# Moving the last batch's key preparation from the prologue into the first trip of the pair loop, on the scalar, vector and tensor engines

A Trainium2 kernel in raw Bass, reviewed for correctness before it was run.

## The reference

~~~python
import numpy as np
import jax
import jax.numpy as jnp
def _softmax(x, axis=-1):
    return jax.nn.softmax(x, axis=axis)
def _gelu(x):
    return jax.nn.gelu(x, approximate=True)
def _silu(x):
    return jax.nn.silu(x)
def _sigmoid(x):
    return jax.nn.sigmoid(x)
def _layernorm(x, axis=-1, eps=1e-05):
    m = jnp.mean(x, axis=axis, keepdims=True)
    v = jnp.var(x, axis=axis, keepdims=True)
    return (x - m) / jnp.sqrt(v + eps)
def _scatter_add(tgt, idx, src, axis=0):
    return tgt.at[idx].add(src)
def _segment_sum(src, seg, n):
    return jax.ops.segment_sum(src, seg, n)
kernel_name = 'mk_flamingo_gated_d1_seqx_r8_5d5a45'
def setup_inputs(seed: int=0):
    np.random.seed(seed)
    _w = jnp.asarray
    def _rec_inputs():
        import jax
        import jax.numpy as jnp
        _rk = jax.random.key(seed)
        x = -0.0002928 + 1 * jax.random.normal(jax.random.fold_in(_rk, 1), (4, 256, 256), jnp.float32)
        _lenS = 256 - jax.random.randint(jax.random.fold_in(_rk, 7), (4,), 0, max(1, 256 // 4) + 1, jnp.int32)
        _lenS2 = 256 - jax.random.randint(jax.random.fold_in(_rk, 8), (4,), 0, max(1, 256 // 4) + 1, jnp.int32)
        _ctx_512P = jax.random.normal(jax.random.fold_in(_rk, 11), (4, 16, 64), jnp.float32)
        _ctx_512c = jax.random.dirichlet(jax.random.fold_in(_rk, 511), 0.3 * jnp.ones((16,), jnp.float32), (4, 256))
        _ctx_512t = jnp.einsum('bsk,bkd->bsd', _ctx_512c, _ctx_512P)
        _ctx_512t = _ctx_512t * jax.lax.rsqrt(jnp.mean(jnp.square(_ctx_512t)) + 1e-12) * 0.953939
        ctx_512 = 0.000227908 + 0.99994 * (_ctx_512t + 0.3 * jax.random.normal(jax.random.fold_in(_rk, 611), (4, 256, 64), jnp.float32))
        _g = jax.random.normal(jax.random.fold_in(_rk, 9001), (2, 1), jnp.float32)
        _g = jnp.sign(_g) * jnp.maximum(jnp.abs(_g), 1.0) + (_g == 0) * 1.0
        g_xattn = _g[0]
        g_ffn = _g[1]
        return (x, ctx_512, g_xattn, g_ffn)
    x, ctx_512, g_xattn, g_ffn = _rec_inputs()
    def _L0_xattn_setup():
        import jax, jax.numpy as jnp
        import numpy as np
        B, S, L = (2, 128, 128)
        DIM_Q, H, K, D_C, D_CQ, R = (256, 16, 128, 64, 192, 64)
        def _rope_tables(seq_len, dim, dtype):
            inv_freq = 1.0 / 10000.0 ** (jnp.arange(0, dim, 2, dtype=dtype) / dim)
            t = jnp.arange(seq_len, dtype=dtype)
            freqs = t[:, None] * inv_freq[None, :]
            sin = jnp.repeat(jnp.sin(freqs), 2, axis=-1)
            cos = jnp.repeat(jnp.cos(freqs), 2, axis=-1)
            return (sin, cos)
        def _rotate_half(x):
            h = x.shape[-1] // 2
            return jnp.concatenate([-x[..., h:], x[..., :h]], axis=-1)
        key = jax.random.key(seed)
        ks = jax.random.split(key, 8)
        s_in = 1.0 / np.sqrt(DIM_Q)
        s_k = 1.0 / np.sqrt(K)
        s_cq = 1.0 / np.sqrt(D_CQ)
        s_c = 1.0 / np.sqrt(D_C)
        return {'hidden_q': jax.random.normal(ks[0], (B, S, DIM_Q), jnp.float32), 'kv_c': jax.random.normal(ks[1], (B, L, D_C), jnp.float32), 'Wq': jax.random.normal(ks[2], (H * K, DIM_Q), jnp.float32) * s_in, 'w_kc_q': jax.random.normal(ks[3], (H, K, D_CQ), jnp.float32) * s_k, 'w_kc_kv': jax.random.normal(ks[4], (H, K, D_C), jnp.float32) * s_k, 'W_qr': jax.random.normal(ks[5], (H, D_CQ, R), jnp.float32) * s_cq / np.sqrt(R), 'W_kr': jax.random.normal(ks[6], (H, D_C, R), jnp.float32) * s_c, 'Wo': jax.random.normal(ks[7], (DIM_Q, H * K), jnp.float32) * s_k}
    _L0_xattn_all = _L0_xattn_setup()
    _L0_xattn_in = {k: v for k, v in _L0_xattn_all.items() if k in ('Wq', 'w_kc_q', 'w_kc_kv', 'W_qr', 'W_kr', 'Wo')}
    del _L0_xattn_all
    def _L0_ffn_setup():
        import jax, jax.numpy as jnp
        import numpy as np
        key = jax.random.key(seed)
        k1, k2, k3, k4 = jax.random.split(key, 4)
        B, S, D_IN, D_OUT = (4, 512, 256, 256)
        x = jax.random.normal(k1, (B, S, D_IN), dtype=jnp.float32)
        weight = jax.random.normal(k2, (D_OUT, D_IN), dtype=jnp.float32) * 0.02
        scale_weight = jax.random.uniform(k3, (D_OUT,), dtype=jnp.float32, minval=0.5, maxval=1.5)
        bias = jax.random.normal(k4, (D_OUT,), dtype=jnp.float32) * 0.02
        return {'x': x, 'weight': weight, 'scale_weight': scale_weight, 'bias': bias}
    _L0_ffn_all = _L0_ffn_setup()
    _L0_ffn_in = {k: v for k, v in _L0_ffn_all.items() if k in ('weight', 'scale_weight', 'bias')}
    del _L0_ffn_all
    return {'x': x, 'ctx_512': ctx_512, 'g_xattn': g_xattn, 'g_ffn': g_ffn, 'L0_xattn_Wq': _L0_xattn_in['Wq'], 'L0_xattn_w_kc_q': _L0_xattn_in['w_kc_q'], 'L0_xattn_w_kc_kv': _L0_xattn_in['w_kc_kv'], 'L0_xattn_W_qr': _L0_xattn_in['W_qr'], 'L0_xattn_W_kr': _L0_xattn_in['W_kr'], 'L0_xattn_Wo': _L0_xattn_in['Wo'], 'L0_ffn_weight': _L0_ffn_in['weight'], 'L0_ffn_scale_weight': _L0_ffn_in['scale_weight'], 'L0_ffn_bias': _L0_ffn_in['bias']}
def reference(x, ctx_512, g_xattn, g_ffn, L0_xattn_Wq, L0_xattn_w_kc_q, L0_xattn_w_kc_kv, L0_xattn_W_qr, L0_xattn_W_kr, L0_xattn_Wo, L0_ffn_weight, L0_ffn_scale_weight, L0_ffn_bias):
    import jax
    import jax.numpy as jnp
    def _L0_xattn_ref(hidden_q, kv_c, Wq, w_kc_q, w_kc_kv, W_qr, W_kr, Wo):
        import jax, jax.numpy as jnp
        import numpy as np
        B, S, L = (2, 128, 128)
        DIM_Q, H, K, D_C, D_CQ, R = (256, 16, 128, 64, 192, 64)
        def _rope_tables(seq_len, dim, dtype):
            inv_freq = 1.0 / 10000.0 ** (jnp.arange(0, dim, 2, dtype=dtype) / dim)
            t = jnp.arange(seq_len, dtype=dtype)
            freqs = t[:, None] * inv_freq[None, :]
            sin = jnp.repeat(jnp.sin(freqs), 2, axis=-1)
            cos = jnp.repeat(jnp.cos(freqs), 2, axis=-1)
            return (sin, cos)
        def _rotate_half(x):
            h = x.shape[-1] // 2
            return jnp.concatenate([-x[..., h:], x[..., :h]], axis=-1)
        b, s, _ = hidden_q.shape
        l = kv_c.shape[1]
        q_hk = (hidden_q @ Wq.T).reshape(b, s, H, K)
        q_big = jnp.einsum('bshk,hkq->bshq', q_hk, w_kc_q)
        sin, cos = _rope_tables(l, D_C, kv_c.dtype)
        kv_rope = kv_c * cos[None] + _rotate_half(kv_c) * sin[None]
        q_r = jnp.einsum('bshq,hqr->bhsr', q_big, W_qr)
        k_r = jnp.einsum('bld,hdr->bhlr', kv_rope, W_kr)
        scores = jnp.einsum('bhsr,bhlr->bhsl', q_r, k_r)
        attn = jax.nn.softmax(scores, axis=-1)
        ctx_c = jnp.einsum('bhsl,bld->bhsd', attn, kv_rope)
        ctx_lat = jnp.einsum('bhsd,hkd->bshk', ctx_c, w_kc_kv)
        out = ctx_lat.reshape(b, s, H * K) @ Wo.T
        return out
    def _L0_ffn_ref(x, weight, scale_weight, bias):
        import jax, jax.numpy as jnp
        import numpy as np
        w = weight * scale_weight[:, None]
        out = jnp.einsum('bsi,oi->bso', x, w) + bias
        return out
    x = x + jnp.tanh(g_xattn[0]) * _L0_xattn_ref(_layernorm(x, axis=-1), ctx_512, L0_xattn_Wq, L0_xattn_w_kc_q, L0_xattn_w_kc_kv, L0_xattn_W_qr, L0_xattn_W_kr, L0_xattn_Wo)
    x = x + jnp.tanh(g_ffn[0]) * _L0_ffn_ref(_layernorm(x, axis=-1), L0_ffn_weight, L0_ffn_scale_weight, L0_ffn_bias)
    return x
_drawn_inputs = setup_inputs
def setup_inputs(seed=0):
    import zlib
    import numpy as np
    out = dict(_drawn_inputs(seed))
    spreads = {}
    factors = {'L0_ffn_bias': 4.489}
    for name, (base, spread) in spreads.items():
        noise = np.random.default_rng([zlib.crc32(name.encode()), seed]).standard_normal(out[name].shape)
        drawn = base * np.exp(spread * noise) if base else spread * noise
        out[name] = jnp.asarray(drawn.astype(out[name].dtype))
    for name, factor in factors.items():
        out[name] = (out[name] * factor).astype(out[name].dtype)
    return out
~~~

## The kernel before

This version passed the check below.

Parts that the change does not touch are left out, as marked.

~~~python
from contextlib import ExitStack
import concourse.bass as bass
from concourse import mybir
P = 128
F32 = mybir.dt.float32
F32R = mybir.dt.float32r
F16 = mybir.dt.float16
ACT = mybir.ActivationFunctionType
ALU = mybir.AluOpType
AX_X = mybir.AxisListType.X
RMAX = bass.bass_isa.ReduceOp.max
B, S, DM = 4, 256, 256
H, K, DC, DQ, R = 16, 128, 64, 192, 64
T = B * S
NT = T // P
NP = H // 2
STEPS = NP * B
IC = DM // P
SC = S // P
QC = 96
EPS = 1e-5
V_TOP = 1024.0
TINY = 1e-20
def flamingo_kernel(nc, x, kv_rope, identities, w_f1, w_q, w_kr, w_o,
                    w_ffn, rows_o, gates, out):
    ctx = ExitStack()
    with ctx:
        def sb(name, shape, dt=F32):
            return ctx.enter_context(nc.sbuf_tensor(name, shape, dt))
        def pb(name, shape):
            return ctx.enter_context(nc.psum_tensor(name, shape, F32))
        def sem(name):
            return ctx.enter_context(nc.semaphore(name))
# ... lines 34 to 101 left out
        def ps_o(t):
            return (ps_c if t > 0 and t % 2 == 0 else ps_a)[:, 0:DM]
        def ps_ct(t):
            return (ps_t[:, 0] if t % 2 else ps_s[:]).rearrange("p j n -> p (j n)")
# ... lines 106 to 127 left out
        dve = sem("dve")
        xn_set, xtlo_set, klo_set, vinv_set, v_set, mlo_set, nlo_set = (sem(n) for n in (
            "xn_set", "xtlo_set", "klo_set", "vinv_set", "v_set", "mlo_set", "nlo_set"))
        max_set, qlo_set, plo_set, cx_set = (sem(n) for n in ("max_set", "qlo_set", "plo_set", "cx_set"))
        vmax_set, const_set, ctlo_set, x1_set, xn2_set, y_set = (sem(n) for n in (
            "vmax_set", "const_set", "ctlo_set", "x1_set", "xn2_set", "y_set"))
# ... lines 134 to 139 left out
        def wait(eng, s, n):
            if not isinstance(n, int) or n > 0:
                eng.wait_ge(s, n)
        def pairs(eng, step):
# ... lines 144 to 147 left out
            step(NP - 1)
        def is_at_most(p, last):
            return p <= last if isinstance(p, int) else True
        def ps_b(b):
            return ps_t[:, b // 2, b % 2, :]
        LN_GROUPS = (range(0, 2), range(2, 4), range(4, NT))
        def rows_first(p, b):
            return b != 1 and is_at_most(p, NP - 3 if b == 3 else NP - 2)
        block = ctx.enter_context(nc.Block())
        @block.sync
        def _(sp):
# ... lines 159 to 191 left out
            def step(p):
                for b in range(B):
                    looks_1 = is_at_most(p, NP - 2) or b + 1 < B
                    if looks_1:
                        put_maxima(p + (b + 1) // B, (b + 1) % B)
                    if is_at_most(p, NP - 2) or b + 3 < B:
                        copy_queries(p + (b + 3) // B, (b + 3) % B)
                    if b == 0 and is_at_most(p, NP - 3):
                        reload(wkr[:], w_kr[p + 2], f3_done, p + 2, wkr_in)
                    if b == 1 and is_at_most(p, NP - 2):
                        reload(wo[:], w_o[p + 1], nf_done, p + 1, wo_in)
                    if b == 2 and is_at_most(p, NP - 4):
                        reload(f1w[:], w_f1[p + 3], f1_done, p + 3, f1w_in)
                    if b == 3 and is_at_most(p, NP - 4):
                        reload(wq[:], w_q[p + 3], f2_done, p + 3, wq_in)
            step(0)
# ... lines 208 to 244 left out
        def _(act):
# ... lines 246 to 254 left out
                                     ACT.Copy).then_inc(mhi_set, 1)
            def fold_n(p):
                wait(act, nf_done, p + 1)
                nc.scalar.activation(n_hi[:, p, :], ps_f[:, 0:DM], ACT.Copy).then_inc(nhi_set, 1)
            def queries_high(p, b):
                wait(act, q_done, 4 * p + b + 1)
                wait(act, st_done, 4 * p + b - 3)
                for h in range(2):
                    ins = nc.scalar.activation(q_hl[0:DC, b, h, :],
                                               ps_a[DC * h:DC * h + DC, 0:S], ACT.Copy)
                ins.then_inc(qhi_set, 1)
            def maxima_row(p, b):
                wait(act, mt_done, 4 * p + b + 1)
                nc.scalar.activation(mxt[:, b, :], ps_s[0:4, 0, 0:P], ACT.Copy).then_inc(mxt_set, 1)
            def exps(p, b):
                g = 4 * p + b
                scores_t = ps_t[:, b % 2, :, :].rearrange("p j n -> p (j n)")
                wait(act, st_done, g + 1)
                wait(act, plo_set, g - 1)
                nc.scalar.activation(p_f32[:, b % 2, :], scores_t, ACT.Exp).then_inc(p32_set, 1)
                if b == 1:
                    fold_n(p)
                if b == 2 and is_at_most(p, NP - 3):
                    fold_g(p + 2)
                if b == 3 and is_at_most(p, NP - 3):
                    fold_mt(p + 2)
                if isinstance(p, int) and p == NP - 1 and b + 2 < B:
                    maxima_row(p, b + 2)
                wait(act, pv_done, g - 3)
                nc.scalar.activation(p_hi[:, b].rearrange("p j h s -> p (j h s)"), scores_t,
                                     ACT.Exp).then_inc(phi_set, 1)
            def context_high(t):
                act.wait_ge(ctt_done, t + 1)
                if t >= 2:
                    act.wait_ge(o_done, t - 1)
                nc.scalar.activation(ct_hi[:, t % 2].rearrange("p a b -> p (a b)"),
                                     ps_ct(t), ACT.Copy).then_inc(cthi_set, 1)
            def deviation(i):
                act.wait_ge(var_set, i + 1)
                group = slice(LN_GROUPS[i].start, LN_GROUPS[i].stop)
                nc.scalar.activation(std[:, group], mv[:, group, 1], ACT.Sqrt, bias=eps[:, 0:1]).then_inc(std_set, 1)
            def normalise(t):
                act.wait_ge(offset_set, 1)
                nc.scalar.activation(xn[:, t, :], x_sb[:, t, :], ACT.Identity, bias=offset[:, t:t + 1],
                                     scale=rstd[:, t:t + 1]).then_inc(xna_set, 1)
            def turned_high(b):
                act.wait_ge(xt_done, b + 1)
                nc.scalar.activation(xt_hi[:, :, b * S:(b + 1) * S], ps_b(b).rearrange("p (c n) -> p c n", c=IC),
                                     ACT.Copy).then_inc(xthi_set, 1)
            def keys_high(b):
                act.wait_ge(k_done, b + 1)
                nc.scalar.activation(k_hi[:, b * S:(b + 1) * S], ps_b(b)[:, 0:S], ACT.Copy).then_inc(khi_set, 1)
            act.wait_ge(eps_set, 1)
            nc.scalar.activation(warm[:], eps[:], ACT.Sqrt)
            deviation(0)
            fold_g(0)
            deviation(1)
            turned_high(0)
            fold_mt(0)
            turned_high(1)
            fold_m(0)
            keys_high(0)
            queries_high(0, 0)
            deviation(2)
            keys_high(1)
            fold_g(1)
            nc.scalar.activation(warm[:], eps[:], ACT.Tanh)
            normalise(4)
            normalise(5)
            queries_high(0, 1)
            turned_high(2)
            fold_mt(1)
            maxima_row(0, 0)
            normalise(6)
            normalise(7)
            queries_high(0, 2)
            turned_high(3)
            act.wait_ge(gate_in, 16)
            nc.scalar.activation(tanhs[:], gate[:], ACT.Tanh).then_inc(tanh_set, 1)
            keys_high(2)
            keys_high(3)
            def step(p):
                for b in range(B):
                    looks_1 = is_at_most(p, NP - 2) or b + 1 < B
                    if looks_1 and not (isinstance(p, int) and p == NP - 1 and b >= 1):
                        maxima_row(p + (b + 1) // B, (b + 1) % B)
                    if is_at_most(p, NP - 2) or b + 3 < B:
                        queries_high(p + (b + 3) // B, (b + 3) % B)
                    if b == 0 and is_at_most(p, NP - 2):
                        fold_m(p + 1)
                    if isinstance(p, int) and p == 0 and b == 0:
                        act.wait_ge(vinv_set, 1)
                        nc.scalar.activation(v_hi[:, :, 0:DC], ps_c[:].rearrange("p (t d) -> p t d", t=NT),
                                             ACT.Copy, scale=vscale[:, 0:1]).then_inc(vhi_set, 1)
                    if isinstance(p, int) and p == NP - 1 and b == B - 1:
                        context_high(0)
                    exps(p, b)
                    if isinstance(p, int) and p == NP - 2 and b == 2:
                        act.wait_ge(tanh_set, 1)
                        act.wait_ge(scaled_set, 1)
                        nc.scalar.activation(wffn_hi[:], wffn[:], ACT.Copy, scale=tanhs[:, 1:2]).then_inc(whi_set, 1)
            pairs(act, step)
            def normed_copy(t):
                act.wait_ge(xt2_done, t + 1)
                if t >= 2:
                    act.wait_ge(ffn_done, t - 1)
                nc.scalar.activation(xt2_hi[:, t % 2].rearrange("p c n -> p (c n)"), ps_x2, ACT.Copy).then_inc(xt2hi_set, 1)
            nc.scalar.activation(warm[:], eps[:], ACT.Sqrt)
            context_high(1)
            nc.scalar.activation(gbias[:], rowo[:, 1, :], ACT.Copy, scale=tanhs[:, 1:2]).then_inc(const_set, 1)
            for t in range(NT):
                if t >= 1:
                    normed_copy(t - 1)
                act.wait_ge(var2_set, t + 1)
                nc.scalar.activation(sd2[:, t % 2:t % 2 + 1], mv2[:, t % 2, 1:2], ACT.Sqrt,
                                     bias=eps[:, 0:1]).then_inc(std2_set, 1)
                if t + 2 < NT:
                    context_high(t + 2)
            normed_copy(NT - 1)
        @block.vector
        def _(v):
            chain = [0]
            def link(ins):
                chain[0] += 1
                ins.then_inc(dve, 1)
                v.wait_ge(dve, chain[0])
            def split_low(out_, whole, high, done):
                nc.vector.tensor_tensor(out_, whole, high, ALU.subtract).then_inc(done, 1)
            def fold_m(p):
                wait(v, mhi_set, p + 1)
                split_low(m_lo[:], ps_f[:, 0:DM].rearrange("p (c n) -> p c n", c=IC), m_hi[:].bitcast(F32), mlo_set)
            def fold_n(p):
                wait(v, nhi_set, p + 1)
                split_low(n_lo[:, p, :], ps_f[:, 0:DM], n_hi[:, p, :].bitcast(F32), nlo_set)
            nc.vector.memset(eps[:], EPS).then_inc(eps_set, 1)
            nc.vector.memset(k_lo[DC:DC + 1, :].bitcast(F32), -1.0)
            nc.vector.memset(v_hi[:, :, DC:DC + 1], 1.0)
            def moments(i):
                v.wait_ge(x_in[i], 16)
                for t in LN_GROUPS[i]:
                    ins = nc.vector.bn_stats(stats[:, t, :], x_sb[:, t, :])
                link(ins)
                for t in LN_GROUPS[i]:
                    ins = nc.vector.bn_aggr(mv[:, t, :], stats[:, t, :])
                ins.then_inc(var_set, 1)
            def normalise(i):
                v.wait_ge(std_set, i + 1)
                group = slice(LN_GROUPS[i].start, LN_GROUPS[i].stop)
                link(nc.vector.reciprocal(rstd[:, group], std[:, group]))
                for t in LN_GROUPS[i]:
                    nc.vector.tensor_scalar(xn[:, t, :], x_sb[:, t, :], mv[:, t, 0:1], rstd[:, t:t + 1],
                                            ALU.subtract, ALU.mult).then_inc(xn_set, 1)
            def turned_low(b):
                v.wait_ge(xthi_set, b + 1)
                rows = slice(b * S, (b + 1) * S)
                split_low(xt_lo[:, :, rows], ps_b(b).rearrange("p (c n) -> p c n", c=IC),
                          xt_hi[:, :, rows].bitcast(F32), xtlo_set)
            def keys_low(b):
                v.wait_ge(khi_set, b + 1)
                rows = slice(b * S, (b + 1) * S)
                split_low(k_lo[0:DC, rows], ps_b(b)[0:DC, 0:S], k_hi[0:DC, rows].bitcast(F32), klo_set)
            def queries_low(p, b):
                wait(v, qhi_set, 4 * p + b + 1)
                for h in range(2):
                    ins = nc.vector.tensor_tensor(q_hl[DC:P, b, h, :], ps_a[DC * h:DC * h + DC, 0:S],
                                                  q_hl[0:DC, b, h, :].bitcast(F32), ALU.subtract)
                ins.then_inc(qlo_set, 1)
            def maxima(p, b, h, nth):
                wait(v, s_done, 2 * (4 * p + b) + nth + 1)
                nc.vector.tensor_reduce(mx[:, b, 2 * h:2 * h + 2], ps_s[:, h, :].rearrange("p (c l) -> p c l", c=SC),
                                        AX_X, ALU.max).then_inc(max_set, 1)
            def context(p, b):
                g = 4 * p + b
                cs = ps_c[:, 0:4 * (DC + 1)].rearrange("p (n d) -> p n d", n=4)
                wait(v, pv_done, g + 1)
                nc.vector.reciprocal(rden[:, b, :], cs[:, :, DC]).then_inc(rec_set, 1)
                wait(v, rec_set, g + 1)
                nc.vector.tensor_tensor(cx[:, SC * b:SC * b + SC, p, :].rearrange("p c (h d) -> p h c d", h=2),
                                        cs[:, :, 0:DC].rearrange("p (h c) d -> p h c d", h=2),
                                        rden[:, b, :].rearrange("p (h c) -> p h c", h=2).unsqueeze(3)
                                        .broadcast_to([P, 2, SC, DC]), ALU.mult).then_inc(cx_set, 1)
            def context_low(t):
                v.wait_ge(cthi_set, t + 1)
                if t >= 2:
                    v.wait_ge(o_done, t - 1)
                nc.vector.tensor_tensor(ct_lo[:, t % 2].rearrange("p a b -> p (a b)"),
                                        ps_ct(t),
                                        ct_hi[:, t % 2].rearrange("p a b -> p (a b)").bitcast(F32),
                                        ALU.subtract).then_inc(ctlo_set, 1)
            moments(0)
            normalise(0)
            moments(1)
            normalise(1)
            turned_low(0)
            turned_low(1)
            fold_m(0)
            moments(2)
            keys_low(0)
            queries_low(0, 0)
            v.wait_ge(std_set, 3)
            last = slice(NT // 2, NT)
            link(nc.vector.reciprocal(rstd[:, last], std[:, last]))
            nc.vector.scalar_tensor_tensor(out=offset[:, last], in0=mv[:, last, 0], scalar=-1.0, in1=rstd[:, last],
                                           op0=ALU.mult, op1=ALU.mult).then_inc(offset_set, 1)
            keys_low(1)
            maxima(0, 0, 0, 0)
            maxima(0, 0, 1, 1)
            queries_low(0, 1)
            turned_low(2)
            v.wait_ge(v_done, 1)
            nc.vector.tensor_reduce(vmax[:], ps_c[:], AX_X, ALU.max,
                                    apply_absolute_value=True).then_inc(vmax_set, 1)
            maxima(0, 1, 0, 0)
            maxima(0, 1, 1, 1)
            queries_low(0, 2)
            turned_low(3)
            def values_scale():
                v.wait_ge(vall_set, 1)
                link(nc.vector.tensor_scalar(vinv[:], vall[:], TINY, 1.0 / V_TOP, ALU.max, ALU.mult))
                nc.vector.reciprocal(vscale[:], vinv[:]).then_inc(vinv_set, 1)
            def values_low():
                v.wait_ge(vhi_set, 1)
                nc.vector.scalar_tensor_tensor(out=v_lo[:], in0=ps_c[:].rearrange("p (t d) -> p t d", t=NT),
                                               scalar=vscale[:, 0:1], in1=v_hi[:, :, 0:DC],
                                               op0=ALU.mult, op1=ALU.subtract).then_inc(v_set, 1)
                v.wait_ge(tanh_set, 1)
                nc.vector.tensor_tensor(ga[:], tanhs[:, 0:1], vinv[:], ALU.mult)
            values_scale()
            keys_low(2)
            keys_low(3)
            def step(p):
                for b in range(B):
                    looks_2 = is_at_most(p, NP - 2) or b + 2 < B
                    looks_3 = is_at_most(p, NP - 2) or b + 3 < B
                    p2, b2 = p + (b + 2) // B, (b + 2) % B
                    folds_3 = b == 0 and is_at_most(p, NP - 2)
                    if looks_2 and not folds_3:
                        maxima(p2, b2, 1, 0)
                    if folds_3:
                        fold_m(p + 1)
                    if looks_3:
                        queries_low(p + (b + 3) // B, (b + 3) % B)
                    if looks_2:
                        maxima(p2, b2, 0, 0 if folds_3 else 1)
                    if looks_2 and folds_3:
                        maxima(p2, b2, 1, 1)
                    if b == 1:
                        fold_n(p)
                    if b >= 2:
                        context(p, b - 2)
                    elif not isinstance(p, int) or p > 0:
                        context(p - 1, b + 2)
                    if isinstance(p, int) and p == 0 and b == 0:
                        values_low()
                    if isinstance(p, int) and p == NP - 1 and b == 1:
                        v.wait_ge(whi_set, 1)
                        nc.vector.scalar_tensor_tensor(out=wffn_lo[:], in0=wffn[:], scalar=tanhs[:, 1:2],
                                                       in1=wffn_hi[:].bitcast(F32), op0=ALU.mult,
                                                       op1=ALU.subtract).then_inc(wlo_set, 1)
                    if isinstance(p, int) and p == NP - 1 and b == B - 2:
                        context_low(0)
            pairs(v, step)
            def normed_low(t):
                v.wait_ge(xt2hi_set, t + 1)
                nc.vector.tensor_tensor(xt2_lo[:, t % 2].rearrange("p c n -> p (c n)"), ps_x2,
                                        xt2_hi[:, t % 2].rearrange("p c n -> p (c n)").bitcast(F32),
                                        ALU.subtract).then_inc(xt2lo_set, 1)
            def residual(t):
                i = t % 2
                v.wait_ge(o_done, t + 1)
                if t >= 2:
                    v.wait_ge(x1b_set, t - 1)
                nc.vector.scalar_tensor_tensor(out=x1[:, i, :], in0=ps_o(t), scalar=ga[:, 0:1], in1=x_sb[:, t, :],
                                               op0=ALU.mult, op1=ALU.add).then_inc(x1_set, 1)
                v.wait_ge(x1_set, t + 1)
                nc.vector.bn_stats(st2[:, i, :], x1[:, i, :]).then_inc(st2_set, 1)
                if 1 <= t < NT - 1:
                    normed_low(t - 1)
                v.wait_ge(st2_set, t + 1)
                nc.vector.bn_aggr(mv2[:, i, :], st2[:, i, :]).then_inc(var2_set, 1)
                if t == NT - 1:
                    normed_low(t - 1)
                v.wait_ge(std2_set, t + 1)
                link(nc.vector.reciprocal(rs2[:, i:i + 1], sd2[:, i:i + 1]))
                nc.vector.tensor_scalar(xn2[:, i, :], x1[:, i, :], mv2[:, i, 0:1], rs2[:, i:i + 1],
                                        ALU.subtract, ALU.mult).then_inc(xn2_set, 1)
            def result(t):
                v.wait_ge(ffn_done, t + 1)
                v.wait_ge(x1b_set, t + 1)
                nc.vector.tensor_tensor(y[:, t, :], ps_y(t), x1b[:, t % 2, :], ALU.add).then_inc(y_set, 1)
            context_low(1)
            context(NP - 1, B - 2)
            for t in range(NT):
                residual(t)
                if t == 0:
                    context(NP - 1, B - 1)
                elif t < NT - 2:
                    result(t - 1)
                if t + 2 < NT:
                    context_low(t + 2)
            result(NT - 3)
            result(NT - 2)
            normed_low(NT - 1)
            result(NT - 1)
        @block.tensor
        def _(pe):
            def mm(o, lhsT, rhs, first, last):
                return nc.tensor.matmul(o, lhsT=lhsT, rhs=rhs, start=first, stop=last)
            def fold_1(p):
                wait(pe, f1w_in, 16 * (p + 1))
                kcq = f1w[:, 0:2 * 2 * K].rearrange("q (c h k) -> q c h k", c=2, h=2)
                wqr = f1w[:, 2 * 2 * K:].rearrange("q (c h r) -> q c h r", c=2, h=2)
                for h in range(2):
                    for c in range(2):
                        ins = mm(ps_f[:, R * h:R * h + R], kcq[:, c, h, :], wqr[:, c, h, :], c == 0, c == 1)
                ins.then_inc(f1_done, 1)
            def fold_2(p):
                wait(pe, g_set, p + 1)
                wait(pe, wq_in, 16 * (p + 1))
                for h in range(2):
                    ins = mm(ps_f[R * h:R * h + R, 0:DM], g_sb[:, R * h:R * h + R], wq[:, h, :], True, True)
                ins.then_inc(f2_done, 1)
            def fold_3(p):
                wait(pe, mtsb_set, p + 1)
                wait(pe, wkr_in, 16 * (p + 1))
# ... lines 580 to 582 left out
            def fold_n(p):
# ... lines 584 to 587 left out
                ins.then_inc(nf_done, 1)
            def queries(p, b):
                wait(pe, mlo_set, p + 1)
                rows = slice(b * S, (b + 1) * S)
# ... lines 592 to 597 left out
            def scores(p, b, h):
                e = 4 * p + b
                wait(pe, qlo_set, e + 1)
                if h == 0:
                    wait(pe, mxt_set, e)
                else:
                    wait(pe, max_set, 2 * e)
                for c in range(SC):
                    ins = mm(ps_s[:, h, S * c:S * c + S], q_hl[:, b, h, P * c:P * c + P],
                             k_hi[:, b * S:(b + 1) * S], True, True)
                ins.then_inc(s_done, 1)
            def scores_t(p, b):
# ... lines 610 to 613 left out
                for j in range(SC):
                    keys = slice(b * S + P * j, b * S + P * j + P)
                    o = ps_t[:, b % 2, j, :]
                    mm(o, k_hi[:, keys], q_hl[:, b].rearrange("k h s -> k (h s)"), True, False)
                    ins = mm(o, k_lo[:, keys], q_hm[:, b].rearrange("k h s -> k (h s)"), False, True)
                ins.then_inc(st_done, 1)
            def turn_maxima(p, b):
                wait(pe, max_set, 2 * (4 * p + b) + 2)
                nc.tensor.transpose(ps_s[0:4, 0, 0:P], mx[:, b, :], ident).then_inc(mt_done, 1)
            def values(p, b):
                g = 4 * p + b
                wait(pe, plo_set, g + 1)
                wait(pe, cx_set, g)
                for h in range(2):
                    for c in range(SC):
                        at = (2 * h + c) * (DC + 1)
                        for j in range(SC):
                            ph = p_hi[:, b, j, h, P * c:P * c + P]
                            pl = p_lo[:, b, j, h, P * c:P * c + P]
                            vh, vl = v_hi[:, SC * b + j, :], v_lo[:, SC * b + j, :]
                            mm(ps_c[:, at:at + DC + 1], ph, vh, j == 0, False)
                            mm(ps_c[:, at:at + DC], ph, vl, False, False)
                            ins = mm(ps_c[:, at:at + DC + 1], pl, vh, False, j == SC - 1)
                ins.then_inc(pv_done, 1)
            def turn_context(t, first=0, end=NP):
                if t >= 2:
                    pe.wait_ge(ctlo_set, t - 1)
                if end == NP:
                    pe.wait_ge(cx_set, STEPS - B + t // SC + 1)
                for p in range(first, end):
                    ins = nc.tensor.transpose(ps_ct(t)[:, P * p:P * p + P], cx[:, t, p, :], ident)
                if end == NP:
                    ins.then_inc(ctt_done, 1)
            def turn_rows(b):
                for c in range(SC):
                    t = SC * b + c
                    if t < NT // 2:
                        pe.wait_ge(xn_set, t + 1)
                    else:
                        pe.wait_ge(xna_set, t - NT // 2 + 1)
                    for i in range(IC):
                        ins = nc.tensor.transpose(ps_b(b)[:, S * i + P * c:S * i + P * c + P],
                                                  xn[:, t, P * i:P * i + P], ident)
                ins.then_inc(xt_done, 1)
            def keys(b):
                pe.wait_ge(turned_set, b + 1)
                pe.wait_ge(xtlo_set, b + 1)
                mm(ps_b(b)[:, 0:S], ident4, turned[:, b * S:(b + 1) * S], True, True).then_inc(k_done, 1)
            fold_1(0)
            pe.wait_ge(ident_in, 16)
            turn_rows(0)
            fold_2(0)
            turn_rows(1)
            fold_3(0)
            keys(0)
            queries(0, 0)
            keys(1)
            fold_1(1)
            pe.wait_ge(klo_set, 1)
            scores(0, 0, 0)
            pe.wait_ge(g_set, 2)
            scores(0, 0, 1)
            queries(0, 1)
            def sum_values(tiles):
                for t in tiles:
                    ins = mm(ps_c[:, DC * t:DC * t + DC], turned[:, P * t:P * t + P], ident4[:, 0:DC], True, True)
                return ins
            pe.wait_ge(turned_set, B)
            sum_values(range(0, NT // 2))
            turn_rows(2)
            pe.wait_ge(max_set, 2)
            fold_2(1)
            turn_maxima(0, 0)
            sum_values(range(NT // 2, NT)).then_inc(v_done, 1)
            pe.wait_ge(klo_set, 2)
            scores(0, 1, 0)
            pe.wait_ge(mtsb_set, 2)
            scores(0, 1, 1)
            pe.wait_ge(xtlo_set, 3)
            queries(0, 2)
            turn_rows(3)
            keys(2)
            keys(3)
            def step(p):
                for b in range(B):
                    looks_1 = is_at_most(p, NP - 2) or b + 1 < B
                    looks_2 = is_at_most(p, NP - 2) or b + 2 < B
                    p1, b1 = p + (b + 1) // B, (b + 1) % B
                    p2, b2 = p + (b + 2) // B, (b + 2) % B
                    if looks_1 and rows_first(p, b):
                        turn_maxima(p1, b1)
                    if is_at_most(p, NP - 2) or b + 3 < B:
                        wait(pe, qlo_set, 4 * p + b + 3)
                        queries(p + (b + 3) // B, (b + 3) % B)
                    folds_3 = b == 0 and is_at_most(p, NP - 2)
                    if folds_3:
                        wait(pe, max_set, 2 * (4 * p + 2))
                        fold_3(p + 1)
                    if looks_1 and not rows_first(p, b):
                        turn_maxima(p1, b1)
                    if looks_2 and not folds_3:
                        if b == 2:
                            wait(pe, nlo_set, p + 1)
                        if b == 3 and is_at_most(p, NP - 3):
                            wait(pe, g_set, p + 3)
                        scores(p2, b2, 1)
                    if isinstance(p, int) and p == NP - 1 and b == B - 1:
                        pe.wait_ge(nlo_set, NP)
                        turn_context(0, 4, NP)
                    if isinstance(p, int) and p == 0 and b == 1:
                        pe.wait_ge(klo_set, B)
                    scores_t(p, b)
                    if looks_2:
                        scores(p2, b2, 0)
                    if folds_3:
                        wait(pe, mlo_set, p + 2)
                        scores(p2, b2, 1)
                    elif b == 1 or b > 1 and is_at_most(p, NP - 3):
                        wait(pe, max_set, 2 * (4 * p + b + 2) + 1)
                        (None, fold_n, fold_1, fold_2)[b](p if b == 1 else p + 2)
                    if isinstance(p, int) and p == 0 and b == 2:
                        pe.wait_ge(v_set, 1)
                    if b >= 2:
                        values(p, b - 2)
                    elif not isinstance(p, int) or p > 0:
                        values(p - 1, b + 2)
                    if isinstance(p, int) and p == NP - 1 and b == B - 2:
                        pe.wait_ge(mxt_set, STEPS)
                        turn_context(0, 0, 4)
            pairs(pe, step)
            def project(t):
                pe.wait_ge(ctlo_set, t + 1)
                if t == 2:
                    pe.wait_ge(cx_set, STEPS)
                if t >= 1:
                    pe.wait_ge(x1_set, max(1, t - 1))
                n = 0
                for p in range(NP):
                    for c, w in ((ct_hi, n_hi), (ct_hi, n_lo), (ct_lo, n_hi)):
                        ins = mm(ps_o(t), c[:, t % 2, p, :], w[:, p, :], n == 0, n == 3 * NP - 1)
                        n += 1
                ins.then_inc(o_done, 1)
            def linear(t):
                pe.wait_ge(xn2_set, t + 1)
                if t >= 1:
                    pe.wait_ge(xt2lo_set, t)
                for c in range(IC):
                    ins = nc.tensor.transpose(ps_x2[:, P * c:P * c + P], xn2[:, t % 2, P * c:P * c + P], ident)
                ins.then_inc(xt2_done, 1)
            def linear_mm(t):
                if t == 0:
                    pe.wait_ge(wlo_set, 1)
                elif t != NT - 2:
                    pe.wait_ge(y_set, min(t, NT - 2))
                n = 0
                for xt, w, ready in ((xt2_hi, wffn_hi, xt2hi_set), (xt2_hi, wffn_lo, xt2hi_set),
                                     (xt2_lo, wffn_hi, xt2lo_set)):
                    pe.wait_ge(ready, t + 1)
                    for c in range(IC):
                        ins = mm(ps_y(t), xt[:, t % 2, c, :], w[:, c, :], n == 0, n == 3 * IC - 1)
                        n += 1
                ins.then_inc(ffn_done, 1)
            pe.wait_ge(phi_set, STEPS - 1)
            turn_context(1)
            project(0)
            values(NP - 1, B - 2)
            turn_context(2)
            values(NP - 1, B - 1)
            project(1)
            for t in range(1, NT - 2):
                linear(t - 1)
                turn_context(t + 2)
                linear_mm(t - 1)
                project(t + 1)
            linear(NT - 3)
            project(NT - 1)
            linear(NT - 2)
            linear_mm(NT - 3)
            linear_mm(NT - 2)
            linear(NT - 1)
            linear_mm(NT - 1)
def _rope():
    import numpy as np
    inv = (1.0 / np.power(np.float32(10000.0), np.arange(0, DC, 2, dtype=np.float32) / np.float32(DC))).astype(np.float32)
    f = (np.arange(S, dtype=np.float32)[:, None] * inv[None, :]).astype(np.float32).astype(np.float64)
    sin, cos = np.repeat(np.sin(f), 2, -1), np.repeat(np.cos(f), 2, -1)
    sin[:, :DC // 2] *= -1.0
    return np.stack([cos, sin]).astype(np.float32)
def kernel(x, ctx_512, g_xattn, g_ffn, L0_xattn_Wq, L0_xattn_w_kc_q, L0_xattn_w_kc_kv, L0_xattn_W_qr,
           L0_xattn_W_kr, L0_xattn_Wo, L0_ffn_weight, L0_ffn_scale_weight, L0_ffn_bias):
    import numpy as np
    import concourse.bacc as bacc
    from concourse.bass_utils import run_bass_kernel_spmd
    A = lambda a: np.ascontiguousarray(np.asarray(a))
# ... lines 808 to 820 left out
    arrays = {
        "x_rows": A(x).reshape(NT, P, DM),
        "kv_rope": np.concatenate([both.transpose(0, 2, 1), rope.transpose(0, 2, 1)], -1).reshape(P, T + S),
        "identities": np.stack([np.eye(P), np.tile(np.eye(DC), (2, 2))], 1).astype(np.float32),
# ... lines 825 to 834 left out
    aps = [nc.dram_tensor(n, a.shape, mybir.dt.from_np(a.dtype), kind="ExternalInput").ap() for n, a in arrays.items()]
    aps[0] = aps[0].rearrange("t p n -> p t n")
    out = nc.dram_tensor("out_dram", (NT, P, DM), F32, kind="ExternalOutput").ap()
# ... lines 838 to 841 left out
~~~

## The change

The prologue made all four batches' keys before the first transposed scores could start. The change delays the keys of batch 3, and its queries in head pair 0, until after `scores_t(0, 0)`, so that the first exponentials start sooner. Each engine's `step` gets a `first` case that runs the deferred work in matching order. The tensor engine gains an explicit wait on `klo_set`; its waits on `qlo_set` and `max_set` move with the deferred work.

~~~diff
--- before.py
+++ after.py
@@ -331,19 +331,21 @@
             turned_high(3)
             act.wait_ge(gate_in, 16)
             nc.scalar.activation(tanhs[:], gate[:], ACT.Tanh).then_inc(tanh_set, 1)
             keys_high(2)
-            keys_high(3)
             def step(p):
                 for b in range(B):
                     looks_1 = is_at_most(p, NP - 2) or b + 1 < B
                     if looks_1 and not (isinstance(p, int) and p == NP - 1 and b >= 1):
                         maxima_row(p + (b + 1) // B, (b + 1) % B)
-                    if is_at_most(p, NP - 2) or b + 3 < B:
+                    first = isinstance(p, int) and p == 0 and b == 0
+                    if not first and (is_at_most(p, NP - 2) or b + 3 < B):
                         queries_high(p + (b + 3) // B, (b + 3) % B)
+                    if first:
+                        keys_high(B - 1)
+                        queries_high(0, B - 1)
                     if b == 0 and is_at_most(p, NP - 2):
                         fold_m(p + 1)
-                    if isinstance(p, int) and p == 0 and b == 0:
                         act.wait_ge(vinv_set, 1)
                         nc.scalar.activation(v_hi[:, :, 0:DC], ps_c[:].rearrange("p (t d) -> p t d", t=NT),
                                              ACT.Copy, scale=vscale[:, 0:1]).then_inc(vhi_set, 1)
                     if isinstance(p, int) and p == NP - 1 and b == B - 1:
@@ -480,20 +482,23 @@
                 v.wait_ge(tanh_set, 1)
                 nc.vector.tensor_tensor(ga[:], tanhs[:, 0:1], vinv[:], ALU.mult)
             values_scale()
             keys_low(2)
-            keys_low(3)
             def step(p):
                 for b in range(B):
                     looks_2 = is_at_most(p, NP - 2) or b + 2 < B
                     looks_3 = is_at_most(p, NP - 2) or b + 3 < B
                     p2, b2 = p + (b + 2) // B, (b + 2) % B
                     folds_3 = b == 0 and is_at_most(p, NP - 2)
                     if looks_2 and not folds_3:
                         maxima(p2, b2, 1, 0)
+                    first = isinstance(p, int) and p == 0 and b == 0
+                    if first:
+                        keys_low(B - 1)
+                        queries_low(0, B - 1)
                     if folds_3:
                         fold_m(p + 1)
-                    if looks_3:
+                    if looks_3 and not first:
                         queries_low(p + (b + 3) // B, (b + 3) % B)
                     if looks_2:
                         maxima(p2, b2, 0, 0 if folds_3 else 1)
                     if looks_2 and folds_3:
@@ -692,22 +697,22 @@
             pe.wait_ge(xtlo_set, 3)
             queries(0, 2)
             turn_rows(3)
             keys(2)
-            keys(3)
             def step(p):
                 for b in range(B):
                     looks_1 = is_at_most(p, NP - 2) or b + 1 < B
                     looks_2 = is_at_most(p, NP - 2) or b + 2 < B
                     p1, b1 = p + (b + 1) // B, (b + 1) % B
                     p2, b2 = p + (b + 2) // B, (b + 2) % B
                     if looks_1 and rows_first(p, b):
                         turn_maxima(p1, b1)
-                    if is_at_most(p, NP - 2) or b + 3 < B:
+                    first = isinstance(p, int) and p == 0 and b == 0
+                    if not first and (is_at_most(p, NP - 2) or b + 3 < B):
                         wait(pe, qlo_set, 4 * p + b + 3)
                         queries(p + (b + 3) // B, (b + 3) % B)
                     folds_3 = b == 0 and is_at_most(p, NP - 2)
-                    if folds_3:
+                    if folds_3 and not first:
                         wait(pe, max_set, 2 * (4 * p + 2))
                         fold_3(p + 1)
                     if looks_1 and not rows_first(p, b):
                         turn_maxima(p1, b1)
@@ -722,8 +727,15 @@
                         turn_context(0, 4, NP)
                     if isinstance(p, int) and p == 0 and b == 1:
                         pe.wait_ge(klo_set, B)
                     scores_t(p, b)
+                    if first:
+                        keys(B - 1)
+                        pe.wait_ge(qlo_set, B - 1)
+                        queries(0, B - 1)
+                        pe.wait_ge(max_set, 4)
+                        fold_3(1)
+                        pe.wait_ge(klo_set, 3)
                     if looks_2:
                         scores(p2, b2, 0)
                     if folds_3:
                         wait(pe, mlo_set, p + 2)
~~~

## The check

The check is the build for the chip, then a run in the instruction-level simulator with its race detector on. The run must end, and the outputs must be finite and agree with the reference within bounds. The ways it can end:

A. it passes
B. a data race: two accesses to the same memory (SBUF, PSUM or DRAM) that nothing orders, a PSUM bank conflict among them
C. a semaphore race: a wait that different increments can meet, or an increment or clear that is not ordered with a wait and can change what the wait sees
D. deadlock or hang: instructions wait on each other for ever, whether the build finds the cycle, the simulator stops, or the run times out
E. NaN or inf turns up in an output or on the way
F. wrong values: finite, but they differ from the reference by more than the check allows
G. a read of memory that was never written or still holds another tile's data, or an access out of bounds
H. the build refuses the kernel: no space, an operand or instruction that the hardware rules do not allow, or a check of the builder such as low-precision accumulation
I. the chip stops the program with an error

## The review, before the run

**Least trusted place: the value split in the scalar engine's `step`.** The diff deletes `if isinstance(p, int) and p == 0 and b == 0:` above `act.wait_ge(vinv_set, 1)`. The wait and the `v_hi` activation keep their indentation, so they now belong to `if b == 0 and is_at_most(p, NP - 2):`. `is_at_most` returns True for a loop register. The activation therefore runs at b = 0 of every pair from 0 to 6, seven times instead of once.

Only the first run is meant. `ps_c` then holds the sums from `sum_values`, and `values(0, 0)` waits for `v_set` before overwriting them. From p = 1 on, `ps_c` holds attention contexts, and `v_hi` is a live operand of every `values` call.

What orders the run at p = 1:
- `vinv_set` was raised once by `values_scale` and stays at 1, so the wait passes at once.
- `fold_m(2)` runs just before it and should follow `fold_3(2)` on the tensor engine. That places the activation after `values(0, 1)`, which PE issued in step (0, 3).
- PE's next `values` call, in step (1, 0), is `values(0, 2)`. It waits for `plo_set` 3 and `cx_set` 2. Neither depends on this activation: the exponentials of (0, 2) come earlier in ACT's queue.
- No engine waits for `vhi_set` above 1. The only wait is `v.wait_ge(vhi_set, 1)` in `values_low`, which runs once.

So ACT writes `v_hi[:, :, 0:DC]` while PE may read `v_hi[:, SC * b + j, :]` in `values(0, 2)`. ACT also reads all 512 columns of `ps_c` while the same matmuls write columns 0 to 259 of that bank. `context(0, 2)` on the vector engine may read the bank at that time too. Both the SBUF pair and the PSUM pair lack an order. The Trainium skill's PSUM page says that two engines on one bank and quadrant at once collide, even at different columns.

If nothing reported this, `v_hi` would hold scaled context sums in place of values, and every later context would be wrong. Those numbers would be finite, so wrong values is the second candidate.

**Deferred keys and queries, checked for a cycle.** PE runs `turn_maxima(0, 1)`, `scores_t(0, 0)`, `keys(3)`, `queries(0, 3)`, `fold_3(1)`, `scores(0, 2, 0)`. ACT runs `maxima_row(0, 1)`, `keys_high(3)`, `queries_high(0, 3)`, `fold_m(1)`. DVE runs `keys_low(3)`, `queries_low(0, 3)`, `fold_m(1)`, then the maxima of batch 2. Each wait points to earlier work in these lists, so no cycle appears.

**Counts.** `qlo_set` 3, `max_set` 4 and `klo_set` 3 are all reached by prologue work. `k_done`, `khi_set` and `klo_set` still reach 4, in batch order. `pe.wait_ge(klo_set, B)` before `scores_t(0, 1)` is met by `keys_low(3)`.

**`ps_t` banks.** `scores_t(0, 0)` writes `ps_t[:, 0]`, which held batches 0 and 1; PE had already waited for `klo_set` 2. `keys(3)` writes `ps_t[:, 1, 1]`, which `turned_low(3)` has finished with through `xtlo_set` 4. `scores_t(0, 1)` reuses `ps_t[:, 1]` only after `klo_set` 4. Safe.

**`ps_a`.** `queries(0, 3)` follows the wait for `qlo_set` 3, so `queries_low(0, 2)` has read the previous contents. Safe.

**`k_hi` for batch 2.** The new `pe.wait_ge(klo_set, 3)` covers the read in `scores(0, 2, 0)`. Safe.

**Semaphore race.** All increments of `vhi_set` come from ACT in order, and the first meets the only wait.

**Build, shapes, uninitialised reads.** Operand forms are unchanged, and every column of `ps_c` was written by `sum_values` before the first read. Nothing suspicious.

Chances: A 3%, B 88%, C 1%, D 2%, E 1%, F 4%, G 0.5%, H 0.3%, I 0.2%.

Forecast: B.

## The result

The version produced NaN or inf.

~~~text
NonfiniteError: v_hi has 368 nonfinite elements, 4.423076923076923%
~~~

## The repair

A later version passed the same check. Against the failing version:

~~~diff
--- before.py
+++ after.py
@@ -339,18 +339,19 @@
                         maxima_row(p + (b + 1) // B, (b + 1) % B)
                     first = isinstance(p, int) and p == 0 and b == 0
                     if not first and (is_at_most(p, NP - 2) or b + 3 < B):
                         queries_high(p + (b + 3) // B, (b + 3) % B)
                     if first:
                         keys_high(B - 1)
                         queries_high(0, B - 1)
                     if b == 0 and is_at_most(p, NP - 2):
                         fold_m(p + 1)
+                    if first:
                         act.wait_ge(vinv_set, 1)
                         nc.scalar.activation(v_hi[:, :, 0:DC], ps_c[:].rearrange("p (t d) -> p t d", t=NT),
                                              ACT.Copy, scale=vscale[:, 0:1]).then_inc(vhi_set, 1)
                     if isinstance(p, int) and p == NP - 1 and b == B - 1:
                         context_high(0)
                     exps(p, b)
                     if isinstance(p, int) and p == NP - 2 and b == 2:
                         act.wait_ge(tanh_set, 1)
                         act.wait_ge(scaled_set, 1)
~~~

## Why

**The fault.** The change deleted `if isinstance(p, int) and p == 0 and b == 0:` in the scalar engine's `step`. The lines below it kept their indentation:

`act.wait_ge(vinv_set, 1)`
`nc.scalar.activation(v_hi[:, :, 0:DC], ps_c[:]..., ACT.Copy, scale=vscale[:, 0:1])`

They fell under `if b == 0 and is_at_most(p, NP - 2):`. With NP = 8, that holds at b = 0 of the pairs 0 to 6, so the value split runs seven times instead of once. The wait holds nothing back after the first run: `values_scale` raises `vinv_set` to 1 once, and it stays there.

**What the repeats read.** At p = 0, `ps_c` holds the value sums from `sum_values`, 8 tiles of 64 columns. Multiplied by `vscale`, which is `V_TOP` divided by the largest absolute value, they stay within 1024. By p = 1, `values` has overwritten columns 0 to 259 (4 blocks of 65) with 64 unnormalised context sums and one denominator per block. The context sums were built from values that already carry the scale. The repeated activation multiplies them by `vscale` a second time and stores the result in `v_hi`.

**How the message arises.** 368 divided by 4.423076923076923% is 8320, which is 128 × 65. That is one operand `v_hi[:, SC * b + j, :]` of a matmul in `values`. The activation's own output would be 128 × 512 elements. So the count fits the matmul's read of the damaged tile.

The declaration of `v_hi` is left out. `F16` is defined, the values are scaled to a top of 1024, and `v_hi` is used without the `.bitcast(F32)` that the other high parts take in the vector engine's lines; all of this points to fp16. Fp16 ends at 65504. A context sum then overflows once it exceeds 65504 / `vscale`, about 64 times the largest absolute value. A context sum can reach 1024 times its sum of weights, so overflow is within reach.

**Which tile.** By the lines shown, columns 260 to 511 of `ps_c` still hold the original sums, so only tiles 0 to 4 change. Tile 4 is the first that `values(0, 2)` reads. It would take three context columns and one denominator column (256 to 259). Three columns make 384 elements, and 368 fits under that. A tile from 0 to 3 with about 4.5% overflow fits too.

**The repair.** The added `if first:` puts the wait and the activation back under p = 0, b = 0. `v_hi` is written once from the value sums and never rewritten while `values` uses it. This cures the cause: the source of the wrong data and the unordered rewrite both go. It is the only line changed, and that version passed. The deferred keys and queries, and the tensor engine's new wait, stayed in place and had no part in the failure.

**Not settled.** The evidence does not show the failing trip or tile, whether the elements were inf or NaN, or whether the race detector would have reported the unordered accesses had the run gone on.

## On a chip

Yes: the code would overwrite live values with rescaled contexts on a chip too, so the outputs would be wrong or nonfinite; this rests on the code and was not run there. ACT's read of `ps_c` can also overlap the tensor engine's writes to it, and the Trainium skill's PSUM page says that two engines on one bank and quadrant at the same time raise a collision error and that the colliding reads return wrong data.

## The review in hindsight

The review named the cause exactly: the deleted guard, the seven runs, the wait that passes at once, and contexts in `ps_c` where value sums had been. It chose B, and the result was E, which it gave 1%.

The step that went wrong is "Those numbers would be finite". No magnitude was worked out. `values_scale` shows `vscale` as 1024 over the largest absolute value, and the context sums in `ps_c` at p = 1 already contain that factor. Applying it twice, into what looks like an fp16 tile given `F16`, `V_TOP` and the missing `.bitcast(F32)`, can pass 65504: a context sum above about 64 times the largest absolute value is enough.

The review also assumed that the race would be reported before any value check. The pair it described is unordered by the lines shown, but the nonfinite check spoke first.

"Every later context would be wrong" goes too far as well. The review itself put the overwritten columns at 0 to 259, so tiles 5 to 7 would receive their old values again. The checks on deadlock, counts and the deferred keys are consistent with the repaired version, which kept those lines and passed.

## What to carry to other kernels

When a diff removes a condition line, check which condition the lines below it now fall under and count how often they run. A wait on a semaphore that is raised once gives no protection from the second run on. When a scaled copy repeats over a reused buffer, multiply out the new magnitudes against the range of the destination dtype before calling the wrong values finite. An element count recovered from an error's percentage can show which operand was being read.
